# First-tile warm-up schedule: order of gate-row store and load, expand stages, residual adds and state steps, with the expand epilogue split into three parts

A Trainium2 kernel in Tile, reviewed for correctness before it was run.

## The reference

~~~python
import numpy as np
import jax
import jax.numpy as jnp
def _softmax(x, axis=-1):
    return jax.nn.softmax(x, axis=axis)
def _gelu(x):
    return jax.nn.gelu(x, approximate=True)
def _silu(x):
    return jax.nn.silu(x)
def _sigmoid(x):
    return jax.nn.sigmoid(x)
def _layernorm(x, axis=-1, eps=1e-05):
    m = jnp.mean(x, axis=axis, keepdims=True)
    v = jnp.var(x, axis=axis, keepdims=True)
    return (x - m) / jnp.sqrt(v + eps)
def _scatter_add(tgt, idx, src, axis=0):
    return tgt.at[idx].add(src)
def _segment_sum(src, seg, n):
    return jax.ops.segment_sum(src, seg, n)
kernel_name = 'mk_adaln_d1_jaxref_r4_99c1df'
def setup_inputs(seed: int=0):
    np.random.seed(seed)
    _w = jnp.asarray
    def _L0_attn_setup():
        import jax, jax.numpy as jnp
        import numpy as np
        INPUT_SIZE = 256
        STATE_SIZE = 256
        OUTPUT_SIZE = 256
        key = jax.random.key(seed)
        ks = jax.random.split(key, 8)
        B, T = (8, 512)
        u = jax.random.normal(ks[0], (B, T, INPUT_SIZE), dtype=jnp.float32)
        log_A = jax.random.normal(ks[1], (STATE_SIZE,), dtype=jnp.float32) * 0.5
        sB = 1.0 / np.sqrt(INPUT_SIZE)
        sC = 1.0 / np.sqrt(STATE_SIZE)
        sD = 1.0 / np.sqrt(INPUT_SIZE)
        W_B = jax.random.uniform(ks[2], (STATE_SIZE, INPUT_SIZE), jnp.float32, -sB, sB)
        b_B = jax.random.uniform(ks[3], (STATE_SIZE,), jnp.float32, -sB, sB)
        W_C = jax.random.uniform(ks[4], (OUTPUT_SIZE, STATE_SIZE), jnp.float32, -sC, sC)
        b_C = jax.random.uniform(ks[5], (OUTPUT_SIZE,), jnp.float32, -sC, sC)
        W_D = jax.random.uniform(ks[6], (OUTPUT_SIZE, INPUT_SIZE), jnp.float32, -sD, sD)
        b_D = jax.random.uniform(ks[7], (OUTPUT_SIZE,), jnp.float32, -sD, sD)
        log_dt = jnp.full((1,), -1.0, dtype=jnp.float32)
        return {'u': u, 'log_A': log_A, 'W_B': W_B, 'b_B': b_B, 'W_C': W_C, 'b_C': b_C, 'W_D': W_D, 'b_D': b_D, 'log_dt': log_dt}
    _L0_attn_in = _L0_attn_setup()
    def _L0_ffn_setup():
        import jax, jax.numpy as jnp
        import numpy as np
        import math
        BETA = 0.9
        THRESHOLD = 1.0
        NUM_STEPS = 5
        ALPHA = 2.0
        @jax.custom_vjp
        def spike_fn(u):
            return (u > 0).astype(u.dtype)
        def _spike_fwd(u):
            return (spike_fn(u), u)
        def _spike_bwd(u, g):
            s = jnp.pi / 2.0 * ALPHA * u
            return (g * (ALPHA / 2.0) / (1.0 + s * s),)
        spike_fn.defvjp(_spike_fwd, _spike_bwd)
        key = jax.random.key(seed)
        k1, k2, k3 = jax.random.split(key, 3)
        n_embd = 256
        x = jax.random.normal(k1, (4, 512, n_embd), dtype=jnp.float32)
        W_fc = jax.random.normal(k2, (4 * n_embd, n_embd), dtype=jnp.float32) / math.sqrt(n_embd)
        W_proj = jax.random.normal(k3, (n_embd, 4 * n_embd), dtype=jnp.float32) / math.sqrt(4 * n_embd)
        return {'x': x, 'W_fc': W_fc, 'W_proj': W_proj}
    _L0_ffn_in = _L0_ffn_setup()
    _L0_c = _w((lambda *s: np.random.randn(*s).astype(np.float32) * 0.05)(16, 256))
    _L0_wmod = _w((lambda *s: np.random.randn(*s).astype(np.float32) * 0.05)(256, 6 * 256) * 256 ** (-0.5))
    _d = {'L0_attn_u': _L0_attn_in['u'], 'L0_attn_log_A': _L0_attn_in['log_A'], 'L0_attn_W_B': _L0_attn_in['W_B'], 'L0_attn_b_B': _L0_attn_in['b_B'], 'L0_attn_W_C': _L0_attn_in['W_C'], 'L0_attn_b_C': _L0_attn_in['b_C'], 'L0_attn_W_D': _L0_attn_in['W_D'], 'L0_attn_b_D': _L0_attn_in['b_D'], 'L0_attn_log_dt': _L0_attn_in['log_dt'], 'L0_ffn_W_fc': _L0_ffn_in['W_fc'], 'L0_ffn_W_proj': _L0_ffn_in['W_proj'], 'L0_c': _L0_c, 'L0_wmod': _L0_wmod}
    _x0 = _d['L0_attn_u']
    _d['L0_attn_u'] = jax.random.normal(jax.random.fold_in(jax.random.key(seed), 1), (16, 1024, 256), dtype=_x0.dtype)
    del _x0
    return _d
def reference(L0_attn_u, L0_attn_log_A, L0_attn_W_B, L0_attn_b_B, L0_attn_W_C, L0_attn_b_C, L0_attn_W_D, L0_attn_b_D, L0_attn_log_dt, L0_ffn_W_fc, L0_ffn_W_proj, L0_c, L0_wmod):
    def _L0_attn_ref(u, log_A, W_B, b_B, W_C, b_C, W_D, b_D, log_dt):
        import jax, jax.numpy as jnp
        import numpy as np
        INPUT_SIZE = 256
        STATE_SIZE = 256
        OUTPUT_SIZE = 256
        dt = jnp.exp(log_dt)
        A = -jnp.exp(log_A)
        A_bar = jnp.exp(A * dt)
        Bu = (jnp.einsum('bti,ni->btn', u, W_B) + b_B) * dt
        Bu_t = jnp.swapaxes(Bu, 0, 1)
        def step(x, bu):
            x = A_bar * x + bu
            return (x, x)
        x0 = jnp.zeros((u.shape[0], A_bar.shape[0]), dtype=u.dtype)
        _, xs = jax.lax.scan(step, x0, Bu_t)
        xs = jnp.swapaxes(xs, 0, 1)
        y = jnp.einsum('btn,on->bto', xs, W_C) + b_C + jnp.einsum('bti,oi->bto', u, W_D) + b_D
        return y
    def _L0_ffn_ref(x, W_fc, W_proj):
        import jax, jax.numpy as jnp
        import numpy as np
        import math
        BETA = 0.9
        THRESHOLD = 1.0
        NUM_STEPS = 5
        ALPHA = 2.0
        @jax.custom_vjp
        def spike_fn(u):
            return (u > 0).astype(u.dtype)
        def _spike_fwd(u):
            return (spike_fn(u), u)
        def _spike_bwd(u, g):
            s = jnp.pi / 2.0 * ALPHA * u
            return (g * (ALPHA / 2.0) / (1.0 + s * s),)
        spike_fn.defvjp(_spike_fwd, _spike_bwd)
        h = jnp.square(jax.nn.relu(jnp.einsum('bsd,fd->bsf', x, W_fc)))
        y = jnp.einsum('bsf,df->bsd', h, W_proj)
        def step(mem, _):
            reset = jax.lax.stop_gradient(spike_fn(mem - THRESHOLD))
            mem_new = BETA * mem + y - reset * THRESHOLD
            spk = spike_fn(mem_new - THRESHOLD)
            return (mem_new, spk)
        mem0 = jnp.zeros_like(y)
        _, spks = jax.lax.scan(step, mem0, None, length=NUM_STEPS)
        return jnp.sum(spks, axis=0) / NUM_STEPS
    x = L0_attn_u
    mod = (_silu(L0_c) @ L0_wmod).reshape(L0_c.shape[0], 6, 1, -1)
    sa, ca, ga, sb, cb, gb = (mod[:, 0], mod[:, 1], mod[:, 2], mod[:, 3], mod[:, 4], mod[:, 5])
    ga = (2 * (ga >= 0) - 1) * jnp.maximum(jnp.abs(ga), 0.25)
    gb = (2 * (gb >= 0) - 1) * jnp.maximum(jnp.abs(gb), 0.25)
    h = _layernorm(x, axis=-1) * (1 + ca) + sa
    x = x + ga * _L0_attn_ref(h, L0_attn_log_A, L0_attn_W_B, L0_attn_b_B, L0_attn_W_C, L0_attn_b_C, L0_attn_W_D, L0_attn_b_D, L0_attn_log_dt)
    h = _layernorm(x, axis=-1) * (1 + cb) + sb
    x = x + gb * _L0_ffn_ref(h, L0_ffn_W_fc, L0_ffn_W_proj)
    return x
_drawn_inputs = setup_inputs
def setup_inputs(seed=0):
    import zlib
    import numpy as np
    out = dict(_drawn_inputs(seed))
    spreads = {}
    factors = {'L0_attn_log_A': 3.858, 'L0_attn_b_B': 6.731, 'L0_attn_b_C': 5.537, 'L0_attn_b_D': 5.578}
    for name, (base, spread) in spreads.items():
        noise = np.random.default_rng([zlib.crc32(name.encode()), seed]).standard_normal(out[name].shape)
        drawn = base * np.exp(spread * noise) if base else spread * noise
        out[name] = jnp.asarray(drawn.astype(out[name].dtype))
    for name, factor in factors.items():
        out[name] = (out[name] * factor).astype(out[name].dtype)
    return out
~~~

## The kernel before

This version produced NaN or inf:

~~~text
NonfiniteError: rows_g_133 has 32768 nan elements, 100%
~~~

~~~python
from contextlib import ExitStack
import numpy as np
import concourse.bass as bass
import concourse.tile as tile
from concourse import mybir
from concourse._compat import with_exitstack
from concourse.masks import make_identity
F32 = mybir.dt.float32
F32R = mybir.dt.float32r
AF = mybir.ActivationFunctionType
ALU = mybir.AluOpType
PSUM = bass.MemoryType.PSUM
P = 128
D = 256
KD = D // P
FF = 1024
KF = FF // P
NB = 16
T = 1024
TT = 512
SUB = TT // P
TILES = NB * T // TT
EPS = 1e-5
HIDB = 4
OB = 3
BETA, THRESHOLD, STEPS = 0.9, 1.0, 5
def spikes(y):
    one, mem, count = np.float32(THRESHOLD), np.float32(0), 0
    for _ in range(STEPS):
        reset = np.float32(mem - one > 0)
        mem = np.float32(np.float32(np.float32(BETA) * mem) + y) - reset * one
        count += int(mem - one > 0)
    return count
def spike_levels():
    levels = []
    for k in range(1, STEPS + 1):
        lo, hi = 0, int(np.float32(4.0).view(np.int32))
        while hi - lo > 1:
            mid = (lo + hi) // 2
            if spikes(np.int32(mid).view(np.float32)) < k:
                lo = mid
            else:
                hi = mid
        levels.append(float(np.int32(lo).view(np.float32)))
    return levels
class InOrder:
    def __init__(self, tc, engine):
        self.tc, self.engine = tc, engine
    def __getattr__(self, name):
        issue = getattr(self.engine, name)
        def issue_in_order(*args, **kwargs):
            return self.tc.keep_in_program_order(issue(*args, **kwargs))
        return issue_in_order
@with_exitstack
def adaln_kernel(ctx: ExitStack, tc: tile.TileContext, x, xq, w_bT, w_cT, w_dT, b_CD, w_fcT, w_projT,
                 cols, wmod, out):
    nc = tc.nc
    V, S, PE, G, Q = (InOrder(tc, e) for e in (nc.vector, nc.scalar, nc.tensor, nc.gpsimd, nc.sync))
    levels = spike_levels()
    const = ctx.enter_context(tc.tile_pool(name="const", bufs=1))
    dram = ctx.enter_context(tc.tile_pool(name="dram", bufs=1, space=bass.MemoryType.DRAM))
    io = ctx.enter_context(tc.tile_pool(name="io", bufs=2))
    work = ctx.enter_context(tc.tile_pool(name="work", bufs=2))
    small = ctx.enter_context(tc.tile_pool(name="small", bufs=4))
    ps_f = ctx.enter_context(tc.tile_pool(name="ps_f", bufs=4, space=PSUM))
    ps_y = ctx.enter_context(tc.tile_pool(name="ps_y", bufs=2, space=PSUM))
    ps_p = ctx.enter_context(tc.tile_pool(name="ps_p", bufs=2, space=PSUM))
    def split(hi, lo, src, E=V):
        S.activation(hi, src, AF.Copy)
        E.tensor_tensor(lo, src, hi.bitcast(F32), ALU.subtract)
    xts, xqs, bcs, gbs = {}, {}, {}, {}
    def load(t):
        if t >= TILES:
            return
        xts[t] = io.tile([P, SUB, D], F32, tag="x", name=f"x_{t}", bufs=3)
        Q.dma_start(out=xts[t], in_=x[t])
    def load_q(t):
        if t >= TILES:
            return
        xqs[t] = io.tile([P, SUB, D], F32, tag="xq", name=f"xq_{t}", bufs=2)
        Q.dma_start(out=xqs[t], in_=xq[t])
    col = const.tile([P, KD * NB + 2 * KD + 1], F32, name="col")
    Q.dma_start(out=col, in_=cols)
    cs = col[:, 0:KD * NB].rearrange("p (k b) -> p k b", k=KD)
    la = col[:, KD * NB:KD * NB + KD]
    bb = col[:, KD * NB + KD:KD * NB + 2 * KD]
    ldt = col[:, KD * NB + 2 * KD:]
    wm1 = work.tile([P, KD, 3 * D], F32, tag="hid", name="wm1", bufs=HIDB)
    wm2 = work.tile([P, KD, 3 * D], F32, tag="hid", name="wm2", bufs=HIDB)
    wm_v = wmod.rearrange("(k p) n -> p k n", p=P)
    load(0)
    Q.dma_start(out=wm1[:, :, 0:D], in_=wm_v[:, :, 0:D])
    fb, fcm, fd = (work.tile([P, KD, D], F32, tag="relu", name=n, bufs=3) for n in ("fb", "fc", "fd"))
    Q.dma_start(out=fb, in_=w_bT.rearrange("(k p) n -> p k n", p=P))
    Q.dma_start(out=wm1[:, :, D:2 * D], in_=wm_v[:, :, D:2 * D])
    Q.dma_start(out=fd, in_=w_dT.rearrange("(k p) n -> p k n", p=P))
    Q.dma_start(out=wm1[:, :, 2 * D:], in_=wm_v[:, :, 2 * D:3 * D])
    spare = work.tile([NB, 8, D], F32, tag="hid", name="spare", bufs=HIDB)
    bcd, rows = spare[0:2, 0], spare[:, 2:5]
    Q.dma_start(out=fcm, in_=w_cT.rearrange("(k p) n -> p k n", p=P))
    Q.dma_start(out=bcd, in_=b_CD.rearrange("(n d) -> n d", n=2))
    load(1)
    Q.dma_start(out=wm2, in_=wm_v[:, :, 3 * D:])
    ff = work.tile([P, KD, FF], F32, tag="hid", name="ff", bufs=HIDB)
    Q.dma_start(out=ff, in_=w_fcT.rearrange("(k p) n -> p k n", p=P))
    load_q(2)
    load(2)
    load_q(3)
    ident = const.tile([P, P], F32, name="ident")
    make_identity(nc, ident)
    first = const.tile([NB, P], F32, name="first")
    G.memset(first, 0.0)
    G.memset(first[0:1], 1.0)
    ones = const.tile([2, NB], F32, name="ones")
    G.memset(ones, 1.0)
    wb = const.tile([P, 2, KD, D], F32R, name="wb")
    wc = const.tile([P, 2, KD, D], F32R, name="wc")
    wd = const.tile([P, 2, KD, D], F32R, name="wd")
    wf = const.tile([P, 2, KD, FF], F32R, name="wf")
    wp = const.tile([P, 2, KF, D], F32R, name="wp")
    bias_b = const.tile([P, KD, NB], F32, name="bias_b")
    bias_f = const.tile([P, KF, NB], F32, name="bias_f")
    s1 = const.tile([P, KD, NB], F32, name="s1")
    s2 = const.tile([P, KD, NB], F32, name="s2")
    sa = const.tile([P, KD, NB], F32, name="sa")
    sb = const.tile([P, KD, NB], F32, name="sb")
    sil = const.tile([P, KD, NB], F32, name="sil")
    edt = const.tile([P, 1], F32, name="edt")
    ea = const.tile([P, KD], F32, name="ea")
    z = const.tile([P, KD], F32, name="z")
    abar = const.tile([P, KD], F32, name="abar")
    rows_a = dram.tile([NB, 2 * D], F32, name="rows_a")
    rows_g = dram.tile([NB, D], F32, name="rows_g")
    def silu_c():
        S.activation(sil, cs, AF.Exp, scale=-1.0)
        S.activation(edt, ldt, AF.Exp)
        S.activation(ea, la, AF.Exp)
        V.tensor_scalar(sil, sil, 1.0, None, ALU.add)
        V.reciprocal(sil, sil)
        V.tensor_tensor(sil, sil, cs, ALU.mult)
    def decay_steps():
        yield V.tensor_scalar(z, ea, edt, -1.0, ALU.mult, ALU.mult)
        yield V.tensor_scalar(z, z, -104.0, 1.0 / 256, ALU.max, ALU.mult)
        factor, r = 1.0, z
        for n in range(9, 1, -1):
            factor *= n
            yield V.scalar_tensor_tensor(abar, r, factor, z, ALU.add, ALU.mult)
            r = abar
        yield V.tensor_scalar(abar, abar, 1.0 / factor, None, ALU.mult)
        for _ in range(8):
            yield V.scalar_tensor_tensor(abar, abar, 2.0, abar, ALU.add, ALU.mult)
        yield V.tensor_scalar(abar, abar, 1.0, None, ALU.add)
    steps = decay_steps()
    def decay(n):
        for _ in range(n):
            next(steps, None)
    def columns(wm, which, name):
        ps = ps_f.tile([P, KD, NB], F32, tag="ps_f", name=f"ps_{name}")
        for m in range(KD):
            at = which * D + m * P
            for k in range(KD):
                PE.matmul(ps[:, m], lhsT=wm[:, k, at:at + P], rhs=sil[:, k], start=k == 0, stop=k == KD - 1)
        return ps
    def gate(wm, name):
        ps = ps_f.tile([NB, D], F32, tag="ps_f", name=f"ps_{name}")
        for k in range(KD):
            PE.matmul(ps, lhsT=sil[:, k], rhs=wm[:, k, 2 * D:], start=k == 0, stop=k == KD - 1)
        return ps
    def gate_rows(ps, row, factor):
        up = spare[:, 6]
        S.activation(up, ps, AF.Abs)
        V.tensor_scalar(up, up, 0.25, factor, ALU.max, ALU.mult)
        V.tensor_scalar(row, ps, 0.0, 2.0, ALU.is_ge, ALU.mult)
        V.scalar_tensor_tensor(row, row, -1.0, up, ALU.add, ALU.mult)
    def load_rows(b):
        bc = io.tile([P, 2, D], F32, tag="bc", name=f"bc_{b}", bufs=2)
        Q.dma_start(
            out=bc.rearrange("p n d -> p (n d)"),
            in_=rows_a[b:b + 1, :].rearrange("o e -> (o e)").partition_broadcast(P),
        )
        bcs[b] = bc
    def load_gb(b):
        gb = io.tile([P, 1, D], F32, tag="gb", name=f"gb_{b}", bufs=2)
        Q.dma_start(
            out=gb[:, 0],
            in_=rows_g[b:b + 1, :].rearrange("o e -> (o e)").partition_broadcast(P),
        )
        gbs[b] = gb
    PASSES = ((0, 0), (1, 0), (0, 1))
    def products(ps, w, v, first, last, stationary_w, passes=PASSES, shared=False):
        for n, (i, j) in enumerate(passes):
            for k in range(2):
                a, c = w(i, k), v(j, k)
                PE.matmul(ps, lhsT=a if stationary_w else c, rhs=c if stationary_w else a,
                          start=first and n == 0 and k == 0, stop=last and n == len(passes) - 1 and k == 1,
                          skip_group_check=shared)
    norms = {}
    class Norm:
        pass
    def moments(key, src, between=lambda: None, blocks=range(SUB)):
        if key not in norms:
            n = norms[key] = Norm()
            n.sts = [small.tile([P, 6], F32, tag=f"st{s}{key[0]}", name=f"st_{key}_{s}", bufs=2)
                     for s in range(SUB)]
        for s in blocks:
            V.bn_stats(norms[key].sts[s], src[:, s])
            between()
    def aggregate(key):
        n = norms[key]
        n.mv = small.tile([P, SUB, 2], F32, tag="mv", name=f"mv_{key}")
        for s in range(SUB):
            V.bn_aggr(n.mv[:, s], n.sts[s])
    def root_in(key, E):
        n = norms[key]
        n.v = small.tile([P, SUB], F32, tag="v", name=f"v_{key}")
        n.m = small.tile([P, SUB], F32, tag="m", name=f"m_{key}")
        E.tensor_scalar(n.v, n.mv[:, :, 1], EPS, 1.0, ALU.add, ALU.mult)
        E.tensor_scalar(n.m, n.mv[:, :, 0], -1.0, 1.0, ALU.mult, ALU.mult)
    def root(key):
        n = norms[key]
        n.q = small.tile([P, SUB], F32, tag="q", name=f"q_{key}")
        S.activation(n.q, n.v, AF.Sqrt)
    def root_inverse(key):
        q = norms[key].q
        V.reciprocal(q, q)
    def newton(key, E, between=lambda: None):
        n = norms[key]
        n.e = small.tile([P, SUB], F32, tag="e", name=f"e_{key}")
        n.r = small.tile([P, SUB], F32, tag="r", name=f"r_{key}")
        E.tensor_tensor(n.e, n.q, n.q, ALU.mult)
        between()
        E.tensor_tensor(n.e, n.e, n.v, ALU.mult)
        between()
        E.tensor_scalar(n.e, n.e, -0.5, 1.5, ALU.mult, ALU.add)
        between()
        E.tensor_tensor(n.r, n.q, n.e, ALU.mult)
        between()
        E.tensor_tensor(n.m, n.m, n.r, ALU.mult)
    def normalise(key, src):
        n = norms.pop(key)
        xn = work.tile([P, SUB, D], F32, tag="xn", name=f"xn_{key}", bufs=3)
        for s in range(SUB):
            S.activation(xn[:, s], src[:, s], AF.Identity, bias=n.m[:, s:s + 1], scale=n.r[:, s:s + 1])
        xns[key] = xn
    def normalise_by(key, src, engines):
        n = norms.pop(key)
        xn = work.tile([P, SUB, D], F32, tag="xn", name=f"xn_{key}", bufs=3)
        for s, E in enumerate(engines):
            if E is S:
                S.activation(xn[:, s], src[:, s], AF.Identity, bias=n.m[:, s:s + 1], scale=n.r[:, s:s + 1])
            else:
                E.tensor_scalar(xn[:, s], src[:, s], n.r[:, s:s + 1], n.m[:, s:s + 1], ALU.mult, ALU.add)
        xns[key] = xn
    def hop(key):
        w = work.tile([P, D // 32, SUB, 32], F32, tag="xn", name=f"w_{key}", bufs=3)
        V.transpose(w.rearrange("p j s u -> p s j u"),
                    xns.pop(key).rearrange("p s (j r) -> p s j r", r=32))
        d = dram.tile([D, TT], F32, tag=f"hop_{key[0]}", name=f"hop_{key}", bufs=2)
        dv = d.rearrange("(j r) (q c) -> q r j c", r=32, q=P // 32)
        for q in range(P // 32):
            Q.dma_start(out=dv[q], in_=w[32 * q:32 * q + 32].rearrange("r j s u -> r j (s u)"))
        v = work.tile([P, KD, TT], F32, tag="turned", name=f"v_{key}", bufs=3)
        Q.dma_start(out=v, in_=d.rearrange("(k p) t -> p k t", p=P))
        vs[key] = v
    def scale_of(key):
        t = int(key[1:])
        return (s1 if key[0] == "a" else s2)[:, :, t // 2:t // 2 + 1]
    def scaled_hi(key, src):
        hs[key] = work.tile([P, 2, KD, TT], F32R, tag="h", name=f"h_{key}", bufs=3)
        scale = scale_of(key)
        for k in range(KD):
            S.activation(hs[key][:, 0, k], src(k), AF.Identity, scale=scale[:, k])
    def scaled_lo(key, src):
        h, scale = hs[key], scale_of(key)
        for k in range(KD):
            V.scalar_tensor_tensor(h[:, 1, k], src(k), scale[:, k], h[:, 0, k].bitcast(F32),
                                   ALU.mult, ALU.subtract)
    def turned_hi(key):
        scaled_hi(key, lambda k: vs[key][:, k])
    def turned_lo(key):
        scaled_lo(key, lambda k: vs[key][:, k])
        vs.pop(key)
    pts = {}
    def transpose(key, pool=ps_f, tag="ps_f"):
        xn = xns.pop(key)
        for k in range(KD):
            ps = pts[key, k] = pool.tile([P, TT], F32, tag=tag, name=f"pt_{key}_{k}")
            for s in range(SUB):
                PE.transpose(ps[:, s * P:(s + 1) * P], xn[:, s, k * P:(k + 1) * P], ident)
    ys, vs, xns, hs, xbs, xss, xsps, x1s, relus, hids, accs, outs = ({} for _ in range(12))
    def residual(t, half, E=G):
        b = t // 2
        xt = xbs[t] = xts[t]
        xt = xt[:, 2 * half:2 * half + 2]
        E.tensor_tensor(xt, xt, bcs[b][:, 1:2].to_broadcast([P, 2, D]), ALU.add)
    pbs = {}
    def state_input(t):
        h = hs[f"a{t}"]
        for m in range(KD):
            ps = pbs[t, m] = ps_f.tile([P, TT], F32, tag="ps_f", name=f"pb_{t}_{m}")
            products(ps, lambda i, k: wb[:, i, k, m * P:(m + 1) * P], lambda j, k: h[:, j, k], True, True, True)
    bus = {}
    def state_bias(t, blocks=range(KD)):
        b = t // 2
        for m in blocks:
            bu = bus[t, m] = work.tile([P, TT], F32, tag="bu", name=f"bu_{t}_{m}")
            S.activation(bu, pbs.pop((t, m)), AF.Identity, bias=bias_b[:, m, b:b + 1])
    def state_scan(t, blocks=range(KD)):
        if t not in xss:
            xss[t] = work.tile([P, KD, TT], F32, tag="xs", name=f"xs_{t}")
        for m in blocks:
            V.tensor_tensor_scan(xss[t][:, m], abar[:, m:m + 1].to_broadcast([P, TT]), bus.pop((t, m)),
                                 xss[t - 1][:, m, TT - 1:TT] if t % 2 else 0.0, ALU.mult, ALU.add)
    def state_hi(t, blocks=slice(0, KD)):
        if t not in xsps:
            xsps[t] = work.tile([P, 2, KD, TT], F32R, tag="xsp", name=f"xsp_{t}", bufs=1)
        S.activation(xsps[t][:, 0, blocks], xss[t][:, blocks], AF.Copy)
    def state_lo(t, blocks=slice(0, KD)):
        V.tensor_tensor(xsps[t][:, 1, blocks], xss[t][:, blocks], xsps[t][:, 0, blocks].bitcast(F32),
                        ALU.subtract)
    def mix_part(t, g, w, a, first, last):
        for late in range(2):
            for j in range(2):
                cols = slice((2 * g + j) * P, (2 * g + j + 1) * P)
                products(ys[t, g][:, j], lambda i, k: w[:, i, k], lambda i, k: a[:, i, k, cols],
                         first and j == 0 and not late, last and late == 1, False,
                         PASSES[2:] if late else PASSES[:2], True)
    def mix_h(t, g):
        if g == 0:
            x1s[t] = work.tile([P, SUB, D], F32, tag="x1", name=f"x1_{t}", bufs=4)
        ys[t, g] = ps_y.tile([P, 2, D], F32, tag="ps_y", name=f"py_{t}_{g}")
        mix_part(t, g, wd, hs[f"a{t}"], True, False)
    def mix_xs(t, g):
        mix_part(t, g, wc, xsps[t], False, True)
    def mix_out(t, g):
        b = t // 2
        dst = x1s[t][:, 2 * g:2 * g + 2]
        V.tensor_tensor(dst, ys.pop((t, g)), bcs[b][:, 0:1].to_broadcast([P, 2, D]), ALU.mult)
        V.tensor_tensor(dst, dst, xbs[t][:, 2 * g:2 * g + 2], ALU.add)
    def expand_begin(t, pair):
        b, h2 = t // 2, hs[f"b{t}"]
        a = relus[t, pair] = work.tile([P, 2, TT], F32, tag="relu", name=f"a_{t}_{pair}", bufs=3)
        ps = [ps_f.tile([P, TT], F32, tag="ps_f", name=f"pf_{t}_{2 * pair + j}") for j in range(2)]
        for j in range(2):
            m = 2 * pair + j
            products(ps[j], lambda i, k: wf[:, i, k, m * P:(m + 1) * P], lambda i, k: h2[:, i, k], True, True, True)
        def rest(part):
            if part == 0:
                for j in range(2):
                    src, dst = ps[j], a[:, j]
                    if t:
                        src = src.rearrange("p (q s u) -> p s q u", q=P // 32, s=SUB)
                        dst = dst.rearrange("p (s q u) -> p s q u", q=P // 32, s=SUB)
                    S.activation(dst, src, AF.Relu, bias=bias_f[:, 2 * pair + j, b:b + 1])
                S.activation(a, a, AF.Square)
            else:
                hid = hids[t, pair] = work.tile([P, 2, 2, TT], F32R, tag="hid", name=f"hid_{t}_{pair}", bufs=HIDB)
                S.activation(hid[:, 0], a, AF.Copy)
        return rest
    def expand(t, pair):
        rest = expand_begin(t, pair)
        rest(0)
        rest(1)
    def hidden_lo(t, pair):
        hid = hids[t, pair]
        V.tensor_tensor(hid[:, 1], relus.pop((t, pair)), hid[:, 0].bitcast(F32), ALU.subtract)
    def contract_part(acc, hid, pair, block, first, passes=PASSES):
        at = slice(block * P, (block + 1) * P)
        products(acc, lambda i, k: wp[:, i, 2 * pair + k], lambda i, k: hid[:, i, k, at],
                 first and pair == 0, pair == KF // 2 - 1 and passes[-1] == PASSES[-1], False, passes, True)
    def contract(t, pair):
        for passes in (PASSES[:2], PASSES[2:]):
            for g in range(SUB // 2):
                if (t, g) not in accs:
                    accs[t, g] = ps_p.tile([P, 2, D], F32, tag="ps_p", name=f"pp_{t}_{g}")
                for j in range(2):
                    contract_part(accs[t, g][:, j], hids[t, pair], pair, 2 * g + j, j == 0 and len(passes) == 2,
                                  passes)
    def spike(t, ps, s):
        n = ps.shape[1]
        o = outs[t, s] = work.tile([P, n, D], F32, tag="o", name=f"o_{t}_{s}", bufs=OB)
        V.tensor_scalar(o, ps, levels[0], None, ALU.is_gt)
        for level in levels[1:]:
            V.scalar_tensor_tensor(o, ps, level, o, ALU.is_gt, ALU.add)
    def output(t, s, E):
        b = t // 2
        o = outs.pop((t, s))
        n = o.shape[1]
        E.tensor_tensor(o, o, gbs[b].to_broadcast([P, n, D]), ALU.mult)
        E.tensor_tensor(o, o, x1s[t][:, s:s + n], ALU.add)
        Q.dma_start(out=out[t, :, s:s + n], in_=o)
    def last_tile(t):
        b, h2 = t // 2, hs[f"b{t}"]
        half = TT // 2
        hid = [work.tile([P, 2, 2, TT], F32R, tag="hid", name=f"hid_{t}_{pair}", bufs=HIDB)
               for pair in range(KF // 2)]
        def expand_half(g, pair):
            a = work.tile([P, 2, half], F32, tag="relu", name=f"a_{t}_{pair}_{g}", bufs=3)
            for j in range(2):
                m = 2 * pair + j
                ps = ps_f.tile([P, half], F32, tag="ps_f", name=f"pf_{t}_{m}_{g}")
                products(ps, lambda i, k: wf[:, i, k, m * P:(m + 1) * P],
                         lambda i, k: h2[:, i, k].rearrange("p (q s u) -> p s q u", q=P // 32, s=SUB)
                         [:, 2 * g:2 * g + 2], True, True, True)
                S.activation(a[:, j], ps, AF.Relu, bias=bias_f[:, m, b:b + 1])
            S.activation(a, a, AF.Square)
            at = slice(g * half, (g + 1) * half)
            split(hid[pair][:, 0, :, at], hid[pair][:, 1, :, at], a)
        acc = ps_p.tile([P, 2, D], F32, tag="ps_p", name=f"pp_{t}_0")
        for pair in range(KF // 2):
            expand_half(0, pair)
        for pair in range(KF // 2):
            expand_half(1, pair)
            for s in range(2):
                contract_part(acc[:, s], hid[pair], pair, s, s == 0)
        spike(t, acc, 0)
        output(t, 0, G)
        late = {}
        for s, pool, tag in ((2, ps_p, "ps_p"), (3, ps_y, "ps_y")):
            late[s] = pool.tile([P, 1, D], F32, tag=tag, name=f"pp_{t}_{s}")
        for s, pairs in ((2, (0, 1, 2)), (3, (0, 1)), (2, (3,)), (3, (2, 3))):
            for pair in pairs:
                contract_part(late[s][:, 0], hid[pair], pair, s, True)
            if 3 in pairs:
                spike(t, late[s], s)
                output(t, s, G if s == 2 else V)
    def halves(w, wt, n, at):
        S.activation(w[:, 0, n, at], wt[:, n, at], AF.Copy)
    def halves_lo(w, wt, n, at, E):
        E.tensor_tensor(w[:, 1, n, at], wt[:, n, at], w[:, 0, n, at].bitcast(F32), ALU.subtract)
    def fc(pair):
        return slice(None), slice(2 * pair * P, (2 * pair + 2) * P)
    def proj(pair):
        return slice(2 * pair, 2 * pair + 2), slice(None)
    zero = work.tile([P, TT], F32, tag="turned", name="zero", bufs=3)
    V.memset(zero, 0.0)
    ps_zero = ps_y.tile([P, TT], F32, tag="ps_y", name="ps_zero")
    def run_idle(n):
        PE.matmul(ps_zero[:, 0:n], lhsT=zero[:, 0:P], rhs=zero[:, 0:n], start=True, stop=True)
    for _ in range(2):
        run_idle(TT)
    silu_c()
    S.activation(sa[:, 0, 0:1], edt, AF.Sqrt)
    ps_sa = columns(wm1, 0, "sa")
    decay(6)
    moments("a0", xts[0], between=lambda: decay(1))
    aggregate("a0")
    root_in("a0", V)
    root("a0")
    S.activation(sa, ps_sa, AF.Copy)
    decay(1)
    ps_ca = columns(wm1, 1, "ca")
    ps_bb = ps_p.tile([P, KD, NB], F32, tag="ps_p", name="ps_bb")
    for m in range(KD):
        for k in range(KD):
            PE.matmul(ps_bb[:, m], lhsT=fb[:, k, m * P:(m + 1) * P], rhs=sa[:, k],
                      start=k == 0, stop=k == KD - 1)
    S.activation(wb[:, 0], fb, AF.Identity, scale=edt)
    S.activation(wd[:, 0], fd, AF.Copy)
    root_inverse("a0")
    newton("a0", V, lambda: decay(1))
    normalise_by("a0", xts[0], (V, S, V, S))
    V.tensor_scalar(s1, ps_ca, 1.0, None, ALU.add)
    V.scalar_tensor_tensor(wb[:, 1], fb, edt, wb[:, 0].bitcast(F32), ALU.mult, ALU.subtract)
    transpose("a0")
    decay(2)
    for m in range(KD):
        V.tensor_scalar(bias_b[:, m], ps_bb[:, m], bb[:, m:m + 1], edt, ALU.add, ALU.mult)
    decay(8)
    scaled_hi("a0", lambda k: pts["a0", k])
    ps_ga = gate(wm1, "ga")
    scaled_lo("a0", lambda k: pts["a0", k])
    V.tensor_tensor(wd[:, 1], fd, wd[:, 0].bitcast(F32), ALU.subtract)
    gate_rows(ps_ga, rows[:, 0], 1.0)
    S.activation(wc[:, 0], fcm, AF.Copy)
    state_input(0)
    ps_bd = ps_p.tile([NB, D], F32, tag="ps_p", name="ps_bd")
    PE.matmul(ps_bd, lhsT=ones, rhs=bcd, start=True, stop=False)
    for k in range(KD):
        PE.matmul(ps_bd, lhsT=sa[:, k], rhs=fd[:, k], start=False, stop=k == KD - 1)
    state_bias(0)
    state_scan(0, (0,))
    V.tensor_tensor(rows[:, 1], ps_bd, rows[:, 0], ALU.mult)
    Q.dma_start(out=rows_a, in_=rows[:, 0:2].rearrange("b n d -> b (n d)"))
    load_rows(1)
    mix_h(0, 0)
    ps_bc = ps_p.tile([P, 2, D], F32, tag="ps_p", name="ps_bc")
    PE.matmul(ps_bc.rearrange("p n d -> p (n d)"), lhsT=first, rhs=rows[:, 0:2].rearrange("b n d -> b (n d)"),
              start=True, stop=True)
    mix_h(0, 1)
    state_hi(0, slice(0, 1))
    state_scan(0, (1,))
    state_lo(0, slice(0, 1))
    V.tensor_tensor(wc[:, 1], fcm, wc[:, 0].bitcast(F32), ALU.subtract)
    state_hi(0, slice(1, 2))
    bcs[0] = io.tile([P, 2, D], F32, tag="bc", name="bc_0", bufs=2)
    S.activation(bcs[0], ps_bc, AF.Copy)
    state_lo(0, slice(1, 2))
    for half in range(2):
        residual(0, half, V)
    mix_xs(0, 0)
    mix_out(0, 0)
    moments("b0", x1s[0], blocks=(0, 1))
    mix_xs(0, 1)
    mix_out(0, 1)
    ps_cb = columns(wm2, 1, "cb")
    ps_sb = columns(wm2, 0, "sb")
    S.activation(sb, ps_sb, AF.Copy)
    moments("b0", x1s[0], blocks=(2, 3))
    aggregate("b0")
    root_in("b0", V)
    root("b0")
    halves(wf, ff, *fc(0))
    moments("a1", xts[1], blocks=(0, 1))
    root_inverse("b0")
    newton("b0", V)
    V.tensor_scalar(s2, ps_cb, 1.0, None, ALU.add)
    normalise_by("b0", x1s[0], (V, S, V, S))
    halves_lo(wf, ff, *fc(0), V)
    ps_gb = gate(wm2, "gb")
    ps_bf = ps_p.tile([P, KF, NB], F32, tag="ps_p", name="ps_bf")
    def shift_f(*blocks):
        for m in blocks:
            for k in range(KD):
                PE.matmul(ps_bf[:, m], lhsT=ff[:, k, m * P:(m + 1) * P], rhs=sb[:, k],
                          start=k == 0, stop=k == KD - 1)
    shift_f(0, 1, 2, 3, 4, 5, 6)
    transpose("b0")
    shift_f(7)
    halves(wf, ff, *fc(1))
    halves_lo(wf, ff, *fc(1), G)
    moments("a1", xts[1], blocks=(2, 3))
    scaled_hi("b0", lambda k: pts["b0", k])
    scaled_lo("b0", lambda k: pts["b0", k])
    V.tensor_copy(bias_f, ps_bf)
    aggregate("a1")
    root_in("a1", V)
    halves(wf, ff, *fc(2))
    root("a1")
    root_inverse("a1")
    newton("a1", V)
    fp = work.tile([P, KF, D], F32, tag="hid", name="fp", bufs=HIDB)
    Q.dma_start(out=fp, in_=w_projT.rearrange("(k p) n -> p k n", p=P))
    load(3)
    def first_period():
        load_gb(0)
        r0 = expand_begin(0, 0)
        r0(0)
        normalise_by("a1", xts[1], (V, S, V, S))
        halves_lo(wf, ff, *fc(2), G)
        r0(1)
        gate_rows(ps_gb, rows[:, 2], 1.0 / STEPS)
        Q.dma_start(out=rows_g, in_=rows[:, 2])
        r1 = expand_begin(0, 1)
        r1(0)
        moments("a2", xqs[2])
        transpose("a1", ps_p, "ps_p")
        scaled_hi("a1", lambda k: pts["a1", k])
        scaled_lo("a1", lambda k: pts["a1", k])
        r2 = expand_begin(0, 2)
        aggregate("a2")
        root_in("a2", V)
        root("a2")
        root_inverse("a2")
        newton("a2", G)
        r1(1)
        hidden_lo(0, 0)
        for half in range(2):
            residual(1, half)
        normalise("a2", xqs[2])
        hop("a2")
        load_q(4)
        halves(wp, fp, *proj(0))
        halves_lo(wp, fp, *proj(0), G)
        state_input(1)
        state_bias(1)
        state_scan(1)
        for g in range(2):
            mix_h(1, g)
        r2(0)
        hidden_lo(0, 1)
        state_hi(1)
        state_lo(1)
        contract(0, 0)
        halves(wp, fp, *proj(1))
        halves_lo(wp, fp, *proj(1), G)
        r2(1)
        moments("a3", xqs[3])
        aggregate("a3")
        root_in("a3", V)
        root("a3")
        root_inverse("a3")
        newton("a3", G)
        halves(wf, ff, *fc(3))
        halves_lo(wf, ff, *fc(3), G)
        for g in range(2):
            mix_xs(1, g)
        turned_hi("a2")
        hidden_lo(0, 2)
        turned_lo("a2")
        for g in range(2):
            mix_out(1, g)
        contract(0, 1)
        normalise("a3", xqs[3])
        hop("a3")
        load_q(5)
        moments("b1", x1s[1])
        for pair in (2, 3):
            halves(wp, fp, *proj(pair))
            halves_lo(wp, fp, *proj(pair), G)
        aggregate("b1")
        root_in("b1", V)
        root("b1")
        root_inverse("b1")
        newton("b1", G)
        state_input(2)
        state_bias(2)
        state_scan(2)
        for half in range(2):
            residual(2, half)
        for g in range(2):
            mix_h(2, g)
        state_hi(2)
        normalise("b1", x1s[1])
        state_lo(2)
        hop("b1")
        load(4)
        load_rows(2)
        r3 = expand_begin(0, 3)
        r3(0)
        moments("a4", xqs[4])
        aggregate("a4")
        root_in("a4", V)
        r3(1)
        root("a4")
        root_inverse("a4")
        newton("a4", G)
        turned_hi("a3")
        hidden_lo(0, 3)
        turned_lo("a3")
        contract(0, 2)
        for g in range(2):
            mix_xs(2, g)
            mix_out(2, g)
        normalise("a4", xqs[4])
        hop("a4")
        state_input(3)
        state_bias(3)
        turned_hi("b1")
        state_scan(3)
        turned_lo("b1")
        state_hi(3)
        moments("b2", x1s[2])
        aggregate("b2")
        root_in("b2", V)
        root("b2")
        root_inverse("b2")
        newton("b2", G)
        state_lo(3)
        for half in range(2):
            residual(3, half)
        contract(0, 3)
        normalise("b2", x1s[2])
        for g in range(2):
            mix_h(3, g)
    def period(t):
        one, two, three, four = (t + n < TILES for n in range(1, 5))
        b2, a3, a4 = f"b{t + 2}", f"a{t + 3}", f"a{t + 4}"
        if t % 2 == 0:
            load_gb(t // 2)
            if four:
                load_rows((t + 4) // 2)
        spike(t - 1, accs.pop((t - 1, 0)), 0)
        if one:
            hop(f"b{t + 1}")
        expand(t, 0)
        output(t - 1, 0, G)
        spike(t - 1, accs.pop((t - 1, 1)), 2)
        output(t - 1, 2, G)
        expand(t, 1)
        hidden_lo(t, 0)
        if four:
            moments(a4, xqs[t + 4])
        hidden_lo(t, 1)
        if three:
            turned_hi(a3)
        if two:
            mix_xs(t + 2, 0)
            mix_out(t + 2, 0)
            mix_xs(t + 2, 1)
            mix_out(t + 2, 1)
        load(t + 4)
        load_q(t + 5)
        expand(t, 2)
        if four:
            aggregate(a4)
            root_in(a4, G)
        if three:
            for half in range(2):
                residual(t + 3, half)
            turned_lo(a3)
        contract(t, 0)
        if two:
            moments(b2, x1s[t + 2])
        if four:
            root(a4)
        if one:
            turned_hi(f"b{t + 1}")
        if four:
            root_inverse(a4)
        if two:
            aggregate(b2)
            root_in(b2, G)
        if four:
            newton(a4, G)
        hidden_lo(t, 2)
        contract(t, 1)
        if one:
            turned_lo(f"b{t + 1}")
        expand(t, 3)
        if two:
            root(b2)
        hidden_lo(t, 3)
        if two:
            root_inverse(b2)
            newton(b2, G)
        if three:
            state_input(t + 3)
            state_bias(t + 3)
            state_scan(t + 3)
        if four:
            normalise(a4, xqs[t + 4])
            hop(a4)
        contract(t, 2)
        if three:
            state_hi(t + 3)
            state_lo(t + 3)
            for g in range(2):
                mix_h(t + 3, g)
        if two:
            normalise(b2, x1s[t + 2])
        contract(t, 3)
    first_period()
    for t in range(1, TILES - 1):
        period(t)
    t = TILES - 2
    for g in range(2):
        spike(t, accs.pop((t, g)), 2 * g)
        output(t, 2 * g, G)
    last_tile(TILES - 1)
_INS = ["x", "xq", "w_bT", "w_cT", "w_dT", "b_CD", "w_fcT", "w_projT", "cols", "wmod"]
def kernel(L0_attn_u, L0_attn_log_A, L0_attn_W_B, L0_attn_b_B, L0_attn_W_C, L0_attn_b_C, L0_attn_W_D,
           L0_attn_b_D, L0_attn_log_dt, L0_ffn_W_fc, L0_ffn_W_proj, L0_c, L0_wmod):
    import concourse.bacc as bacc
    from concourse.bass_utils import run_bass_kernel_spmd
    def rows(v):
        v = np.asarray(v)
        return v.reshape(KD, P, -1).transpose(1, 0, 2).reshape(P, -1)
    laid = {
        "x": np.asarray(L0_attn_u).reshape(TILES, SUB, P, D).transpose(0, 2, 1, 3),
        "xq": np.asarray(L0_attn_u).reshape(TILES, P // 32, SUB, 32, D).transpose(0, 1, 3, 2, 4).reshape(TILES, P, SUB, D),
        "w_bT": np.asarray(L0_attn_W_B).T, "w_cT": np.asarray(L0_attn_W_C).T,
        "w_dT": np.asarray(L0_attn_W_D).T,
        "b_CD": np.concatenate([np.asarray(L0_attn_b_C), np.asarray(L0_attn_b_D)]),
        "w_fcT": np.asarray(L0_ffn_W_fc).T, "w_projT": np.asarray(L0_ffn_W_proj).T,
        "cols": np.concatenate([rows(np.asarray(L0_c).T), rows(L0_attn_log_A), rows(L0_attn_b_B),
                                np.broadcast_to(np.asarray(L0_attn_log_dt), (P, 1))], axis=1),
        "wmod": L0_wmod,
    }
    nc = bacc.Bacc("TRN2", target_bir_lowering=False, num_devices=1)
    arrays, args = {}, []
    for name in _INS:
        a = np.ascontiguousarray(laid[name])
        arrays[f"in_{name}"] = a
        args.append(nc.dram_tensor(f"in_{name}", a.shape, mybir.dt.from_np(a.dtype), kind="ExternalInput").ap())
    out = nc.dram_tensor("out_0", (TILES, P, SUB, D), F32, kind="ExternalOutput").ap()
    with tile.TileContext(nc) as tc:
        adaln_kernel(tc, *args, out)
    r = run_bass_kernel_spmd(nc, [arrays], core_ids=[0])
    laid_out = np.asarray(r.results[0]["out_0"]).reshape(TILES, P, SUB, D)
    return laid_out.transpose(0, 2, 1, 3).reshape(NB, T, D)
~~~

## The change

The broadcast load of the second gate's first row is placed behind the DMA that stores the gate rows to DRAM. The epilogue of an expand pair is cut into relu, square and round-copy, so that each can be placed separately on the scalar queue. `first_period` is then re-threaded around these pieces, with residual adds, norm statistics and turned scaling moved to where their engines have room. The steady-state `period` should issue the same instructions as before.

~~~diff
--- before.py
+++ after.py
@@ -351,17 +351,18 @@
                     if t:
                         src = src.rearrange("p (q s u) -> p s q u", q=P // 32, s=SUB)
                         dst = dst.rearrange("p (s q u) -> p s q u", q=P // 32, s=SUB)
                     S.activation(dst, src, AF.Relu, bias=bias_f[:, 2 * pair + j, b:b + 1])
+            elif part == 1:
                 S.activation(a, a, AF.Square)
             else:
                 hid = hids[t, pair] = work.tile([P, 2, 2, TT], F32R, tag="hid", name=f"hid_{t}_{pair}", bufs=HIDB)
                 S.activation(hid[:, 0], a, AF.Copy)
         return rest
     def expand(t, pair):
         rest = expand_begin(t, pair)
-        rest(0)
-        rest(1)
+        for part in range(3):
+            rest(part)
     def hidden_lo(t, pair):
         hid = hids[t, pair]
         V.tensor_tensor(hid[:, 1], relus.pop((t, pair)), hid[:, 0].bitcast(F32), ALU.subtract)
     def contract_part(acc, hid, pair, block, first, passes=PASSES):
@@ -542,63 +543,68 @@
     fp = work.tile([P, KF, D], F32, tag="hid", name="fp", bufs=HIDB)
     Q.dma_start(out=fp, in_=w_projT.rearrange("(k p) n -> p k n", p=P))
     load(3)
     def first_period():
-        load_gb(0)
         r0 = expand_begin(0, 0)
         r0(0)
+        r0(1)
         normalise_by("a1", xts[1], (V, S, V, S))
         halves_lo(wf, ff, *fc(2), G)
-        r0(1)
         gate_rows(ps_gb, rows[:, 2], 1.0 / STEPS)
         Q.dma_start(out=rows_g, in_=rows[:, 2])
+        load_gb(0)
         r1 = expand_begin(0, 1)
         r1(0)
         moments("a2", xqs[2])
+        aggregate("a2")
+        root_in("a2", V)
         transpose("a1", ps_p, "ps_p")
         scaled_hi("a1", lambda k: pts["a1", k])
         scaled_lo("a1", lambda k: pts["a1", k])
         r2 = expand_begin(0, 2)
-        aggregate("a2")
-        root_in("a2", V)
         root("a2")
         root_inverse("a2")
         newton("a2", G)
+        for half in range(2):
+            residual(1, half)
+        r0(2)
         r1(1)
         hidden_lo(0, 0)
-        for half in range(2):
-            residual(1, half)
-        normalise("a2", xqs[2])
-        hop("a2")
-        load_q(4)
         halves(wp, fp, *proj(0))
         halves_lo(wp, fp, *proj(0), G)
         state_input(1)
         state_bias(1)
         state_scan(1)
+        r1(2)
+        normalise("a2", xqs[2])
+        hop("a2")
+        load_q(4)
+        for half in range(2):
+            residual(2, half)
         for g in range(2):
             mix_h(1, g)
-        r2(0)
-        hidden_lo(0, 1)
         state_hi(1)
         state_lo(1)
+        hidden_lo(0, 1)
+        r2(0)
+        r2(1)
         contract(0, 0)
-        halves(wp, fp, *proj(1))
-        halves_lo(wp, fp, *proj(1), G)
-        r2(1)
         moments("a3", xqs[3])
         aggregate("a3")
         root_in("a3", V)
         root("a3")
         root_inverse("a3")
         newton("a3", G)
+        halves(wp, fp, *proj(1))
+        halves_lo(wp, fp, *proj(1), G)
         halves(wf, ff, *fc(3))
         halves_lo(wf, ff, *fc(3), G)
+        r2(2)
         for g in range(2):
             mix_xs(1, g)
         turned_hi("a2")
+        turned_lo("a2")
         hidden_lo(0, 2)
-        turned_lo("a2")
         for g in range(2):
             mix_out(1, g)
         contract(0, 1)
         normalise("a3", xqs[3])
@@ -615,30 +621,28 @@
         newton("b1", G)
         state_input(2)
         state_bias(2)
         state_scan(2)
-        for half in range(2):
-            residual(2, half)
         for g in range(2):
             mix_h(2, g)
         state_hi(2)
         normalise("b1", x1s[1])
         state_lo(2)
+        turned_hi("a3")
+        turned_lo("a3")
         hop("b1")
         load(4)
         load_rows(2)
         r3 = expand_begin(0, 3)
-        r3(0)
+        for part in range(3):
+            r3(part)
         moments("a4", xqs[4])
         aggregate("a4")
         root_in("a4", V)
-        r3(1)
         root("a4")
         root_inverse("a4")
         newton("a4", G)
-        turned_hi("a3")
         hidden_lo(0, 3)
-        turned_lo("a3")
         contract(0, 2)
         for g in range(2):
             mix_xs(2, g)
             mix_out(2, g)
@@ -649,17 +653,17 @@
         turned_hi("b1")
         state_scan(3)
         turned_lo("b1")
         state_hi(3)
+        state_lo(3)
+        for half in range(2):
+            residual(3, half)
         moments("b2", x1s[2])
         aggregate("b2")
         root_in("b2", V)
         root("b2")
         root_inverse("b2")
         newton("b2", G)
-        state_lo(3)
-        for half in range(2):
-            residual(3, half)
         contract(0, 3)
         normalise("b2", x1s[2])
         for g in range(2):
             mix_h(3, g)
~~~

## The check

The check is the build for the chip, then a run in the instruction-level simulator with its race detector on. The run must end, and the outputs must be finite and agree with the reference within bounds. The ways it can end:

A. it passes
B. a data race: two accesses to the same memory (SBUF, PSUM or DRAM) that nothing orders, a PSUM bank conflict among them
C. a semaphore race: a wait that different increments can meet, or an increment or clear that is not ordered with a wait and can change what the wait sees
D. deadlock or hang: instructions wait on each other for ever, whether the build finds the cycle, the simulator stops, or the run times out
E. NaN or inf turns up in an output or on the way
F. wrong values: finite, but they differ from the reference by more than the check allows
G. a read of memory that was never written or still holds another tile's data, or an access out of bounds
H. the build refuses the kernel: no space, an operand or instruction that the hardware rules do not allow, or a check of the builder such as low-precision accumulation
I. the chip stops the program with an error

## The review, before the run

**Gate rows, the earlier NaN.** `load_gb(0)` now follows `Q.dma_start(out=rows_g, in_=rows[:, 2])`. The Trainium skill's DMA page says that two DMAs on one queue are not ordered by the queue, so a tracked dependency is needed. `rows_g` is a DRAM tile with the write now first in program order. The `rows_a` to `load_rows(1)` pair already has this form. The first reader of `gbs[0]` is `output(0, 0, G)` in `period(1)`. Safe.

**Three-part epilogue.** Part 0 is relu, part 1 is square in place, and the `else` branch creates `hid`. `expand` loops over `range(3)`, so `period` issues the same sequence. In the warm-up each pair gets 0, 1, 2 in order, and every `hidden_lo(0, p)` follows part 2 of its pair. `hids` is therefore filled and `hid[:, 0]` written before it is read.

**Slots.** The engines keep program order, so a first write placed before the last access of the tile whose slot it needs could deadlock.
- `hid` (4): wm1, spare, wm2, ff. `fp` can take wm1. hid(0,0) and hid(0,1) take wm2 (free after gate "gb") and spare (free after the `rows_g` store). `r2(2)` follows both `contract(0, 0)` and the last read of `ff`. Pair 3 follows the last read of `fp`. Safe.
- `relu` (3): `r2(0)` is the third expand tile, and the setup tiles are finished. `r3(0)` follows `hidden_lo(0, 0)`. Safe.
- `ps_f` (4): the peak is pf_0_4, pf_0_5, pb_1_0 and pb_1_1, exactly four. Nothing else asks for this tag before `state_bias(1)` and `r2(0)` release them. Safe but tight.
- `h` (3): `turned_hi("a3")` now precedes pair 3's expand, so h_b0 is still live. h_a1 ended at `mix_h(1, 1)` and h_a2 at `mix_h(2, 1)`, both earlier. h_b1 comes after the expand. Safe.
- `ps_p` (2): pt_a1_0/1 end at `scaled_lo("a1")`, before `contract(0, 0)`. `ps_y` (2): each `mix_h(t)` follows `mix_out(t-1)`. Safe.
- `xsp` (1): `state_hi(t)` follows `mix_xs(t-1, 1)` for t = 1, 2, 3. Safe.
- `x` (3): `load(4)` follows `mix_out(1)`. `xq` (2): `load_q(4)` follows `normalise("a2")`. `bc` (2): `load_rows(2)` follows the last use of bc_0 in `mix_out(1)`. Safe.
- `xn` and `turned` (3 each): each hop consumes its source soon after. v_a3 is now consumed before `hop("b1")`, which lowers pressure. The small norm tiles stay within their rotations.

**In-place adds.** `residual(1)` overwrites `xts[1]` after `normalise_by("a1", ...)`. `residual(2)` moves earlier, but a2's statistics and normalisation read `xqs[2]`, a separate tile, and `bcs[1]` is loaded in setup. `residual(3)` uses `xts[3]`, loaded before `first_period`. The matching `mix_out` follows each. Safe.

**Weights before use.** fc(2) lo precedes pair 2's expand, and fc(3) hi/lo precede pair 3's. proj(0), proj(1) and proj(2..3) precede `contract(0, 0)`, `contract(0, 1)` and `contract(0, 2)`. Safe.

**PSUM accumulation.** The PSUM page says that a start clears the written bits of the whole bank in the quadrants it touches. Only j = 0 of the first product starts a shared bank, so j = 1 overwrites and later passes add. The new order puts other banks' work between `mix_h(1)` and `mix_xs(1)`, not another start in the same bank. Safe.

**Hand-over to `period(1)`.** x1_0 to x1_2, xn_b2, v_a4, h_b1, py_3 and both accumulators of tile 0 exist as before. Arithmetic is unchanged, and the spike thresholds see the same operand order.

**Least trusted place:** the wait chain at `r1(2)`, where the scalar queue may need the spare slot. That slot waits on the `rows_g` store, which needs `gate_rows`, whose scalar and vector instructions are all earlier in their queues. No later instruction feeds it, so there is no cycle. The remaining risk is that the former run stopped at `rows_g`, leaving later code unexercised in that run.

A 88%, B 1%, C 1%, D 4%, E 1%, F 3%, G 1%, H 1%, I 0%.

Forecast: A

## The result

The version passed the check.

## Why

**Read of `rows_g`.** The earlier run stopped with `rows_g_133 has 32768 nan elements, 100%`. There `load_gb(0)` stood first in `first_period`, and `Q.dma_start(out=rows_g, in_=rows[:, 2])` came later on the same in-order queue. When the load was issued, no earlier write existed for it to depend on. The count fits that load: one row of 256 elements broadcast to 128 partitions is 32768, while `rows_g` itself holds 16 × 256 = 4096.

The new version puts `load_gb(0)` after the store. The dependency tracker then sees a write before the read, and the load waits for the store. The first reader of `gbs[0]` is `output(t - 1, 0, G)` in `period(1)`, much later. The pass agrees with this. No run with only this line moved is shown.

**Slots of tag `hid` (4).** Before `r0(2)`, `fp` reuses one of wm1 and wm2, and `hid_0_0` can take the other. `hid_0_1` is first written in `r1(2)` and needs the slot of `spare`, because `ff` and `fp` are still in use and `hid_0_0` is live. `spare` is released by the `rows_g` store, which needs `gate_rows(ps_gb, rows[:, 2], 1.0 / STEPS)`. All of `gate_rows` stands before `r1(2)`.

A slip would be to put `r0(2)` and then `r1(2)` ahead of `gate_rows` where it stands now. The waiter would then be the scalar copy into `hid_0_1`, first in code. `spare` would be held until the later scalar `Abs` had run. The other three slots would also need later scalar work: `halves(wf, ff, *fc(3))`, the `halves` of `fp`, and, for `contract(0, 0)`, `halves(wp, fp, *proj(0))`. That would be a deadlock (not run).

`hid_0_2` in `r2(2)` follows `contract(0, 0)` and `halves_lo(wf, ff, *fc(3), G)`. `hid_0_3` follows `contract(0, 1)` and the last `halves_lo` on `fp`.

**PSUM tag `ps_f` (4).** After `r2 = expand_begin(0, 2)`, pf_0_4 and pf_0_5 stay live while `state_input(1)` fills pb_1_0 and pb_1_1. That is four. The next request is `state_input(2)`, after `state_bias(1)` and `r2(0)`.

**Moved residuals.** `residual(2)` adds in place to `xts[2]`, but the a2 statistics and normalisation read `xqs[2]`. `residual(1)` still follows `normalise_by("a1", xts[1], (V, S, V, S))`. Had a2 been normalised from `xts[2]`, as a1 is from `xts[1]`, moving the add ahead of other readers would have needed a fresh check.

**Early `turned_hi("a3")`.** Tag `h` has three slots. `h_b0` is still needed by `expand_begin(0, 3)`, and h_a1 and h_a2 were last read by `mix_h(1, 1)` and `mix_h(2, 1)`, both earlier. `h_b1` is written after pair 3 has been expanded.

**Three parts.** `expand` runs `for part in range(3)`, and in the warm-up r0 to r3 each call parts 0, 1 and 2 in that order. A missing part 2 would leave `hids[0, pair]` undefined and stop the build at `hidden_lo`. A missing part 1 would leave relu unsquared, which is finite and wrong (neither run).

The pass gives no margin against the bounds, and no timing that shows whether the new order is faster.

## On a chip

The Trainium skill's page "ScalarE: Activation LUTs" gives measured errors of up to 165 ULP for exp on trn2, over inputs in [1, 2), and the code feeds `AF.Exp` results into the decay, the input scale and the silu modulation ahead of hard spike thresholds. A chip run would have to show that no more spike counts flip than the bounds allow. No chip result or timing is shown.

## The review in hindsight

The forecast was right. The deciding step was the first one: it compared the code order of the `rows_g` store and `load_gb(0)`, matched it to the `rows_a` pair that already had the safe form, and then counted slots for most of the moved first writes.

Its least trusted place, the wait at `r1(2)` for the `spare` slot, was well chosen, and its argument that nothing later on the scalar queue feeds that slot holds.

There is one small gap. The `ps_f` line names only the peak of pf_0_4, pf_0_5, pb_1_0 and pb_1_1, and leaves out `ps_gb`, which holds a bank of the same tag from `gate(wm2, "gb")` until `gate_rows`. Counting it changes nothing: beside pf_0_0 and pf_0_1 it makes three live tiles. The review also did not list the tags `xs` and `bu`, whose writers and readers kept their relative order.

## What to carry to other kernels

When a value goes out to DRAM and comes back, check that the store stands before the load in program order, because the load is made to wait only for a write that stands before it in the code. When an epilogue is split or moved, recount each tag at every first write and ask whether the release of the needed slot depends on a later instruction of the same in-order engine. Before moving an in-place update earlier, list every reader of the old bytes and see whether it reads that tile or a separate copy.
